# Pre-credited semaphores in place of zero-valued waits, across the attention, residual and expert phases

A Trainium2 kernel in raw Bass, reviewed for correctness before it was run.

## The reference

~~~python
import numpy as np
import jax
import jax.numpy as jnp
def _softmax(x, axis=-1):
    return jax.nn.softmax(x, axis=axis)
def _gelu(x):
    return jax.nn.gelu(x, approximate=True)
def _silu(x):
    return jax.nn.silu(x)
def _sigmoid(x):
    return jax.nn.sigmoid(x)
def _layernorm(x, axis=-1, eps=1e-05):
    m = jnp.mean(x, axis=axis, keepdims=True)
    v = jnp.var(x, axis=axis, keepdims=True)
    return (x - m) / jnp.sqrt(v + eps)
def _scatter_add(tgt, idx, src, axis=0):
    return tgt.at[idx].add(src)
def _segment_sum(src, seg, n):
    return jax.ops.segment_sum(src, seg, n)
kernel_name = 'mk_seq_postln_d1_jaxref_r4_d1227e'
def setup_inputs(seed: int=0):
    np.random.seed(seed)
    _w = jnp.asarray
    def _L0_attn_setup():
        import jax, jax.numpy as jnp
        import numpy as np
        import math
        N_HEAD = 16
        N_EMBD = 512
        HEAD_DIM = 128
        N_LAYER = 24
        EPS = 1e-05
        def _get_alibi_slopes(n_heads):
            def pow2(n):
                start = 2 ** (-2 ** (-(math.log2(n) - 3)))
                return [start * start ** i for i in range(n)]
            if math.log2(n_heads).is_integer():
                return pow2(n_heads)
            c = 2 ** math.floor(math.log2(n_heads))
            s = pow2(c)
            extra = _get_alibi_slopes(2 * c)
            return s + extra[0::2][:n_heads - c]
        ALIBI_SLOPES = jnp.asarray(np.array(_get_alibi_slopes(N_HEAD), dtype=np.float32))
        def rmsnorm(x, w, eps=EPS):
            xf = x.astype(jnp.float32)
            out = xf * jax.lax.rsqrt(jnp.mean(xf * xf, axis=-1, keepdims=True) + eps)
            return (out * w.astype(jnp.float32)).astype(x.dtype)
        key = jax.random.key(seed)
        ks = jax.random.split(key, 8)
        B, T, C, H, D = (2, 512, N_EMBD, N_HEAD, HEAD_DIM)
        sc = 1.0 / math.sqrt(C)
        proj_std = 0.5 / math.sqrt(C) / math.sqrt(N_LAYER)
        return {'x': jax.random.normal(ks[0], (B, T, C), jnp.float32), 'Wq': jax.random.normal(ks[1], (C, H * D), jnp.float32) * sc, 'Wk': jax.random.normal(ks[2], (C, H * D), jnp.float32) * sc, 'Wv': jax.random.normal(ks[3], (C, H * D), jnp.float32) * sc, 'Wproj': jax.random.normal(ks[4], (H * D, C), jnp.float32) * proj_std, 'q_rms_w': jnp.ones((D,), jnp.float32), 'k_rms_w': jnp.ones((D,), jnp.float32), 'subln_w': jnp.ones((D,), jnp.float32)}
    _L0_attn_in = _L0_attn_setup()
    def _L0_ffn_setup():
        import jax, jax.numpy as jnp
        import numpy as np
        NUM_EXPERTS = 8
        TOP_K = 2
        key = jax.random.key(seed)
        k1, k2, k3, k4 = jax.random.split(key, 4)
        B, T, C, E, D = (4, 512, 512, NUM_EXPERTS, 512)
        scale = 0.02
        return {'x': jax.random.normal(k1, (B, T, C), dtype=jnp.float32), 'w_router': jax.random.normal(k2, (C, E), dtype=jnp.float32) * scale, 'w_fc': jax.random.normal(k3, (E, C, D), dtype=jnp.float32) * scale, 'w_proj': jax.random.normal(k4, (E, D, C), dtype=jnp.float32) * scale}
    _L0_ffn_in = _L0_ffn_setup()
    _d = {'L0_attn_x': _L0_attn_in['x'], 'L0_attn_Wq': _L0_attn_in['Wq'], 'L0_attn_Wk': _L0_attn_in['Wk'], 'L0_attn_Wv': _L0_attn_in['Wv'], 'L0_attn_Wproj': _L0_attn_in['Wproj'], 'L0_attn_q_rms_w': _L0_attn_in['q_rms_w'], 'L0_attn_k_rms_w': _L0_attn_in['k_rms_w'], 'L0_attn_subln_w': _L0_attn_in['subln_w'], 'L0_ffn_w_router': _L0_ffn_in['w_router'], 'L0_ffn_w_fc': _L0_ffn_in['w_fc'], 'L0_ffn_w_proj': _L0_ffn_in['w_proj']}
    _x0 = _d['L0_attn_x']
    _d['L0_attn_x'] = jax.random.normal(jax.random.fold_in(jax.random.key(seed), 1), (4, 512, 512), dtype=_x0.dtype)
    del _x0
    return _d
def reference(L0_attn_x, L0_attn_Wq, L0_attn_Wk, L0_attn_Wv, L0_attn_Wproj, L0_attn_q_rms_w, L0_attn_k_rms_w, L0_attn_subln_w, L0_ffn_w_router, L0_ffn_w_fc, L0_ffn_w_proj):
    def _L0_attn_ref(x, Wq, Wk, Wv, Wproj, q_rms_w, k_rms_w, subln_w):
        import jax, jax.numpy as jnp
        import numpy as np
        import math
        N_HEAD = 16
        N_EMBD = 512
        HEAD_DIM = 128
        N_LAYER = 24
        EPS = 1e-05
        def _get_alibi_slopes(n_heads):
            def pow2(n):
                start = 2 ** (-2 ** (-(math.log2(n) - 3)))
                return [start * start ** i for i in range(n)]
            if math.log2(n_heads).is_integer():
                return pow2(n_heads)
            c = 2 ** math.floor(math.log2(n_heads))
            s = pow2(c)
            extra = _get_alibi_slopes(2 * c)
            return s + extra[0::2][:n_heads - c]
        ALIBI_SLOPES = jnp.asarray(np.array(_get_alibi_slopes(N_HEAD), dtype=np.float32))
        def rmsnorm(x, w, eps=EPS):
            xf = x.astype(jnp.float32)
            out = xf * jax.lax.rsqrt(jnp.mean(xf * xf, axis=-1, keepdims=True) + eps)
            return (out * w.astype(jnp.float32)).astype(x.dtype)
        B, T, C = x.shape
        H, D = (N_HEAD, HEAD_DIM)
        q = (x @ Wq).reshape(B, T, H, D)
        k = (x @ Wk).reshape(B, T, H, D)
        v = (x @ Wv).reshape(B, T, H, D)
        q = rmsnorm(q, q_rms_w)
        k = rmsnorm(k, k_rms_w)
        idx = jnp.arange(T)
        dist = jnp.maximum(idx[:, None] - idx[None, :], 0).astype(jnp.float32)
        bias = -dist[None, :, :] * ALIBI_SLOPES[:, None, None]
        causal = idx[:, None] >= idx[None, :]
        scale = 1.0 / math.sqrt(D)
        scores = jnp.einsum('bthd,bshd->bhts', q, k) * scale + bias[None]
        scores = jnp.where(causal[None, None], scores, -jnp.inf)
        attn = jax.nn.softmax(scores, axis=-1)
        y = jnp.einsum('bhts,bshd->bhtd', attn, v)
        y = rmsnorm(y, subln_w)
        y = y.transpose(0, 2, 1, 3).reshape(B, T, H * D)
        return y @ Wproj
    def _L0_ffn_ref(x, w_router, w_fc, w_proj):
        import jax, jax.numpy as jnp
        import numpy as np
        NUM_EXPERTS = 8
        TOP_K = 2
        B, T, C = x.shape
        E = w_fc.shape[0]
        x_flat = x.reshape(-1, C)
        N = x_flat.shape[0]
        router_logits = x_flat @ w_router
        top_vals, top_idx = jax.lax.top_k(router_logits, TOP_K)
        probs = jax.nn.softmax(top_vals, axis=-1)
        rows = jnp.arange(N)[:, None]
        w_tok = jnp.zeros((N, E), dtype=x.dtype).at[rows, top_idx].add(probs)
        h = jnp.einsum('nc,ecd->ned', x_flat, w_fc)
        h = jnp.square(jax.nn.relu(h))
        y = jnp.einsum('ned,edc->nec', h, w_proj)
        out = jnp.einsum('nec,ne->nc', y, w_tok)
        return out.reshape(B, T, C)
    x = L0_attn_x
    x = _layernorm(x + _L0_attn_ref(x, L0_attn_Wq, L0_attn_Wk, L0_attn_Wv, L0_attn_Wproj, L0_attn_q_rms_w, L0_attn_k_rms_w, L0_attn_subln_w), axis=-1)
    x = _layernorm(x + _L0_ffn_ref(x, L0_ffn_w_router, L0_ffn_w_fc, L0_ffn_w_proj), axis=-1)
    return x
_drawn_inputs = setup_inputs
def setup_inputs(seed=0):
    import zlib
    import numpy as np
    out = dict(_drawn_inputs(seed))
    spreads = {'L0_attn_q_rms_w': (1.0, 0.2),
     'L0_attn_k_rms_w': (1.0, 0.2),
     'L0_attn_subln_w': (1.0, 0.2)}
    factors = {}
    for name, (base, spread) in spreads.items():
        noise = np.random.default_rng([zlib.crc32(name.encode()), seed]).standard_normal(out[name].shape)
        drawn = base * np.exp(spread * noise) if base else spread * noise
        out[name] = jnp.asarray(drawn.astype(out[name].dtype))
    for name, factor in factors.items():
        out[name] = (out[name] * factor).astype(out[name].dtype)
    return out
~~~

## The kernel before

This version passed the check below.

Parts that the change does not touch are left out, as marked.

~~~python
from contextlib import ExitStack
import numpy as np
import concourse.bass as bass
from concourse import mybir
dt = mybir.dt
F32, F32R = dt.float32, dt.float32r
ALU = mybir.AluOpType
ACT = mybir.ActivationFunctionType
AX = mybir.AxisListType
P = 128
B, T, C = 4, 512, 512
H, D = 16, 128
EPS = 1e-5
NT = B * T // P
TB = T // P
CT = C // P
HG = 4
NHG = H // HG
GW = HG * D
MASKED = 1e30
E = 8
F = 512
FT = F // P
SLOT_TILES = 2 * NT + E
def attention_phase(nc, sem, x_t, wq, wk, wv, qk_w, consts, y_scratch, slots_x):
    ident_d, dist_d, slopes_d = consts
    ctx = ExitStack()
    with ctx:
        def sb(name, shape, dtype=F32):
            return ctx.enter_context(nc.sbuf_tensor(name, shape, dtype))
# ... lines 31 to 44 left out
        kt_lo = sb("kt_lo", [P, 2, HG, T], F32R)
        vs = sb("vs", [P, 2, TB, GW])
        qt_hi = sb("qt_hi", [P, HG, P], F32R)
        qt_lo = sb("qt_lo", [P, HG, P], F32R)
# ... lines 49 to 66 left out
        def ps(name):
            return ctx.enter_context(nc.psum_tensor(name, [P, GW], F32))
# ... lines 69 to 71 left out
        const_loaded = sem("const_loaded")
        x_loaded = [sem("x_loaded0"), sem("x_loaded1")]
        w_loaded = sem("w_loaded")
        w_rounded, w_ready = sem("w_rounded"), sem("w_ready")
# ... lines 76 to 85 left out
        scored, logits_ready, probs_ready = sem("scored"), sem("logits_ready"), sem("probs_ready")
        probs_turned, prob_t_ready = sem("probs_turned"), sem("prob_t_ready")
        y_done = sem("y_done")
        slots_cleared = sem("slots_cleared")
        y_stored = [sem("y_stored0"), sem("y_stored1")]
        set_up, scale_set, biases_set = sem("set_up"), sem("scale_set"), sem("biases_set")
        block = ctx.enter_context(nc.Block())
        its = NHG * B
        RB = 3
        @block.sync
        def _(sp):
            sp.dma_start(ident[:, :], ident_d).then_inc(const_loaded, 16)
            sp.dma_start(dist[:, :], dist_d).then_inc(const_loaded, 16)
            sp.dma_start(slopes[:, :], slopes_d).then_inc(const_loaded, 16)
            sp.dma_start(qkw[:, :], qk_w).then_inc(const_loaded, 16)
            def load_w(rnd, parity):
                hg, c = (rnd // CT) % NHG, rnd % CT
                for m, w in enumerate((wq, wk, wv)):
                    sp.dma_start(w_raw[:, parity, m, :],
                                 w[bass.ds(c * P, P), bass.ds(hg * GW, GW)]).then_inc(w_loaded, 16)
            def load_x(tile, parity):
                sp.dma_start(x_raw[:, parity, :], x_t[tile]).then_inc(x_loaded[parity], 16)
            load_w(0, 0)
            load_x(0, 0)
# ... lines 110 to 117 left out
            sp.dma_start(slots_x.rearrange("(k p) c -> p k c", p=P),
                         zeros[:, :].unsqueeze(1).to_broadcast([P, SLOT_TILES, C])).then_inc(slots_cleared, 16)
            with sp.Fori(0, its) as it:
                sp.wait_ge(w_ready, it * RB + (CT - 1) * RB + 1)
                w_rnd = it + CT
                for m, w in enumerate((wq, wk, wv)):
                    sp.dma_start(w_raw[:, bass.ds(it % 2, 1), m, :],
                                 w[bass.ds((w_rnd % CT) * P, P), bass.ds(((w_rnd // CT) % NHG) * GW, GW)])\
                        .then_inc(w_loaded, 16)
                for i in range(TB):
                    sp.wait_ge(x_ready, it * TB + i + 3)
                    sp.dma_start(x_raw[:, i % 2, :],
                                 x_t[bass.ds((it * TB + i + 4) % NT, 1), :, :].rearrange("o p c -> (o p) c"))\
                        .then_inc(x_loaded[i % 2], 16)
                    sp.wait_ge(y_normed, it * TB + i + 1)
                    sp.dma_start(y_scratch[bass.ds(it * TB + i, 1), :, :].rearrange("o p c -> (o p) c"),
                                 yn[:, i % 2, :]).then_inc(y_stored[i % 2], 16)
            sp.wait_ge(y_normed, its * TB + 1)
            sp.dma_start(y_scratch[its * TB, :, :], yn[:, 0, :]).then_inc(y_stored[0], 16)
            sp.wait_ge(slots_cleared, 16)
            sp.wait_ge(x_loaded[0], 16 * (its * TB // 2 + 2))
            sp.wait_ge(x_loaded[1], 16 * (its * TB // 2 + 2))
            sp.wait_ge(y_stored[0], 16 * (its * TB // 2 + 1))
            sp.wait_ge(y_stored[1], 16 * (its * TB // 2))
        @block.scalar
        def _(act):
            def round_w(m, rnd_parity, hg_parity, c, count):
                act.wait_ge(w_loaded, count)
                nc.scalar.activation(w_hi[:, hg_parity, m, c, :], w_raw[:, rnd_parity, m, :], ACT.Copy)\
                    .then_inc(w_rounded, 1)
            def round_x(parity, count):
                act.wait_ge(x_loaded[parity], count)
                nc.scalar.activation(x_hi[:, parity, :], x_raw[:, parity, :], ACT.Copy).then_inc(x_rounded, 1)
            def square(out, src, projected, count, done):
                act.wait_ge(projected, count)
                nc.scalar.activation(out[:, :], src[:, :], ACT.Square, scale=float(D) ** -0.5).then_inc(done, 1)
            def round_k(parity, i, count):
# ... lines 155 to 178 left out
            nc.scalar.activation(ysq[:, :], y_ps[:, :], ACT.Square, scale=float(D) ** -0.5).then_inc(y_squared, 1)
            with act.Fori(0, its) as it:
                for i in range(TB):
                    n = it * TB + i
                    width = P * (i + 1)
                    now = it % 2
                    nxt, nxt_i = (now, i + 1) if i < TB - 1 else ((it + 1) % 2, 0)
                    def softmax(h):
                        act.wait_ge(logits_ready, n * HG + h + 1)
# ... lines 188 to 197 left out
                    keep_prob_t(0)
                    act.wait_ge(x_loaded[i % 2], it * 32 + 16 * (i // 2 + 2))
                    nc.scalar.activation(x_hi[:, i % 2, :], x_raw[:, i % 2, :], ACT.Copy).then_inc(x_rounded, 1)
                    softmax(1)
                    square(qsq, q_ps, q_projected, n + 2, q_squared)
                    keep_prob_t(1)
                    if i < RB:
                        act.wait_ge(w_loaded, it * 48 + 48 * (CT + 1))
                        nc.scalar.activation(
                            w_hi[:, bass.ds((it // CT + 1) % 2, 1), i, bass.ds(it % CT, 1), :].rearrange("p a b c -> p (a b c)"),
                            w_raw[:, bass.ds(it % 2, 1), i, :].rearrange("p a c -> p (a c)"), ACT.Copy)\
                            .then_inc(w_rounded, 1)
                    softmax(2)
# ... lines 211 to 225 left out
        @block.gpsimd
        def _(pool):
            def rstd(ms, me, r, summed, biased, ready, count, add):
                pool.wait_ge(summed, count)
                nc.gpsimd.tensor_tensor(me, ms, add, ALU.add).then_inc(biased, 1)
                pool.wait_ge(biased, count)
                nc.gpsimd.tensor_tensor(r, me, half[:, :], ALU.pow).then_inc(ready, 1)
            pool.wait_ge(set_up, 5)
            rstd(k_ms, k_me, k_r, k_summed, k_biased, k_rstd, 1, eps[:, :])
            rstd(q_ms, q_me, q_r, q_summed, q_biased, q_rstd, 1, eps[:, :])
            with pool.Fori(0, its) as it:
                for i in range(TB):
                    n = it * TB + i
                    rstd(y_ms, y_me, y_r, y_summed, y_biased, y_rstd, n + 1,
                         sum_eps[:, ((i + 1) % 2) * HG:((i + 1) % 2 + 1) * HG])
                    rstd(k_ms, k_me, k_r, k_summed, k_biased, k_rstd, n + 2, eps[:, :])
                    rstd(q_ms, q_me, q_r, q_summed, q_biased, q_rstd, n + 2, eps[:, :])
            rstd(y_ms, y_me, y_r, y_summed, y_biased, y_rstd, its * TB + 1, sum_eps[:, HG:2 * HG])
        @block.vector
        def _(dve):
# ... lines 246 to 287 left out
            with dve.Fori(0, NHG) as hg:
# ... lines 289 to 291 left out
                dve.wait_ge(biases_set, hg * HG + HG)
                dve.nop(nofuse=True)
                with dve.Fori(0, B) as b:
                    it = hg * B + b
                    for i in range(TB):
                        n = it * TB + i
                        width = P * (i + 1)
                        nxt, nxt_i = (it % 2, i + 1) if i < TB - 1 else ((it + 1) % 2, 0)
                        def logits(h):
                            dve.wait_ge(scored, n * HG + h + 1)
                            dve.nop(nofuse=True)
                            nc.vector.tensor_tensor_reduce(
                                out=logit[:, 0:width], in0=score_ps[:, 0:width],
                                in1=bias[:, h, T - width:T], scale=1.0, scalar=3e38,
                                op0=ALU.add, op1=ALU.min, accum_out=least[:, h:h + 1]).then_inc(logits_ready, 1)
                        logits(0)
                        row_means(ysq, y_ms, y_squared, n + 1, y_summed)
                        dve.wait_ge(y_stored[i % 2], it * 32 + 16 * (i // 2))
                        normalise(yn[:, i % 2, :], y_ps, y_r, y_rstd, n + 1, y_normed)
                        row_means(ksq, k_ms, k_squared, n + 2, k_summed)
                        logits(1)
                        normalise(kn[:, :], k_ps, k_r, k_rstd, n + 2, k_normed)
                        dve.wait_ge(x_rounded, n + 3)
                        nc.vector.tensor_tensor(x_lo[:, i % 2, :], x_raw[:, i % 2, :], x_hi[:, i % 2, :],
                                                ALU.subtract).then_inc(x_ready, 1)
                        row_means(qsq, q_ms, q_squared, n + 2, q_summed)
                        logits(2)
                        normalise(qn[:, :], q_ps, q_r, q_rstd, n + 2, q_normed)
                        dve.wait_ge(k_rounded, n + 2)
# ... lines 321 to 325 left out
                            ALU.subtract).then_inc(k_ready, 1)
                        logits(3)
                        split_q(n + 2)
                        if i < RB:
                            dve.wait_ge(w_rounded, it * RB + CT * RB + i + 1)
                            blk = (slice(None), bass.ds((hg + 1) % 2, 1), i, bass.ds(b, 1), slice(None))
                            nc.vector.tensor_tensor(
                                w_lo[blk].rearrange("p a b c -> p (a b c)"),
                                w_raw[:, bass.ds(it % 2, 1), i, :].rearrange("p a c -> p (a c)"),
                                w_hi[blk].rearrange("p a b c -> p (a b c)"), ALU.subtract).then_inc(w_ready, 1)
            row_means(ysq, y_ms, y_squared, its * TB + 1, y_summed)
            dve.wait_ge(y_stored[0], 16 * (its * TB // 2))
            normalise(yn[:, 0, :], y_ps, y_r, y_rstd, its * TB + 1, y_normed)
        @block.tensor
        def _(pe):
            def project(out, m, x_buf, parity, first=0, last=3 * CT):
                for s in range(first, last):
                    c, part = divmod(s, 3)
                    xs = (x_hi, x_hi, x_lo)[part][:, x_buf, c * P:(c + 1) * P]
                    w = (w_hi, w_lo, w_hi)[part]
                    if isinstance(parity, int):
                        ws = w[:, parity, m, c, :]
                    else:
# ... lines 349 to 365 left out
            turn(qt_ps, qn, q_turned)
            with pe.Fori(0, its) as it:
                for i in range(TB):
                    n = it * TB + i
                    now = it % 2
                    xb = (i + 1) % 2
                    wp = (it // B) % 2 if i < TB - 1 else ((it + 1) // B) % 2
                    width = P * (i + 1)
                    def score(h):
# ... lines 375 to 399 left out
                    pe.wait_ge(x_ready, n + 2)
                    if i == TB - 1:
                        pe.wait_ge(w_ready, it * RB + (CT + 1) * RB)
                    project(k_ps, 1, xb, wp).then_inc(k_projected, 1)
                    turn_probs(0)
# ... lines 405 to 424 left out
def residual_phase(nc, sem, y_scratch, w_proj, subln_w, x_d, ident_d, w_router, x1, logits):
    ctx = ExitStack()
    with ctx:
        def sb(name, shape, dtype=F32):
            return ctx.enter_context(nc.sbuf_tensor(name, shape, dtype))
# ... lines 430 to 448 left out
        def ps(name):
            return ctx.enter_context(nc.psum_tensor(name, [P, C], F32))
# ... lines 451 to 455 left out
        y_loaded = [sem("y_loaded0"), sem("y_loaded1")]
        x_loaded = [sem("xn_loaded0"), sem("xn_loaded1")]
        set_up = sem("p_set_up")
        y_turned, yt_rounded, yt_ready = sem("y_turned"), sem("yt_rounded"), sem("yt_ready")
        projected, summed, stats_done = sem("projected"), sem("res_summed"), sem("stats_done")
        var_ready, var_biased, rstd_ready = sem("var_ready"), sem("var_biased"), sem("rstd_ready")
        x1_ready, x1_turned, x1_t_ready = sem("x1_ready"), sem("x1_turned"), sem("x1_t_ready")
        x1_kept = sem("x1_kept")
        routed, logits_kept = sem("routed"), sem("logits_kept")
        block = ctx.enter_context(nc.Block())
        pairs = NT // 2
        y_tiles = y_scratch[1:1 + NHG * NT, :, :].rearrange("(g t) p c -> t p g c", g=NHG)
        x_tiles = x_d.rearrange("(t p) c -> t p c", p=P)
        wp_tiles = w_proj.rearrange("(g h p) c -> g p h c", h=HG, p=P)
        @block.sync
        def _(sp):
            sp.dma_start(wp_raw[:, 0, :, :], wp_tiles[0]).then_inc(wp_loaded, 16)
            sp.dma_start(y_raw[:, 0, :, :], y_tiles[0]).then_inc(y_loaded[0], 16)
            sp.dma_start(ident[:, :], ident_d).then_inc(const_loaded, 16)
            sp.dma_start(subln[:, :], subln_w).then_inc(const_loaded, 16)
            sp.dma_start(w_r[:, :, :], w_router.rearrange("(c p) e -> p c e", p=P)).then_inc(const_loaded, 16)
            for g in range(1, NHG):
                sp.wait_ge(wp_ready, HG * (g - 1) + 1)
                sp.dma_start(wp_raw[:, g % 2, :, :], wp_tiles[g]).then_inc(wp_loaded, 16)
            sp.dma_start(x_nat[:, 0, :], x_tiles[0]).then_inc(x_loaded[0], 16)
            with sp.Fori(0, pairs) as pair:
                for b in range(2):
                    t = pair * 2 + b
                    sp.wait_ge(y_turned, t * NHG + NHG)
                    if b == 0:
# ... lines 486 to 488 left out
                        sp.wait_ge(summed, t + 1)
                        sp.nop(nofuse=True)
                        sp.dma_start(x_nat[:, 1, :],
                                     x_tiles[bass.ds(t + 1, 1), :, :].rearrange("o p c -> (o p) c"))\
                            .then_inc(x_loaded[1], 16)
                    else:
                        nxt = (t + 1) % NT
# ... lines 496 to 498 left out
                        sp.wait_ge(summed, t + 1)
                        sp.nop(nofuse=True)
                        sp.dma_start(x_nat[:, 0, :],
                                     x_tiles[bass.ds(nxt, 1), :, :].rearrange("o p c -> (o p) c"))\
                            .then_inc(x_loaded[0], 16)
            sp.wait_ge(y_loaded[0], 16 * (pairs + 1))
            sp.wait_ge(x_loaded[0], 16 * (pairs + 1))
        @block.scalar
        def _(act):
            def round_y(buf, g, count):
                act.wait_ge(y_turned, count)
                nc.scalar.activation(yt_hi[:, buf, g, :], turn_ps[g][:, :], ACT.Copy, scale=subln[:, 0:1])\
                    .then_inc(yt_rounded, 1)
            def keep_x1(slot, count):
                act.wait_ge(x1_ready, count)
                out = x1[:, slot, :] if isinstance(slot, int) else \
                    x1[:, bass.ds(slot, 1), :].rearrange("p a c -> p (a c)")
                nc.scalar.activation(out, x1_now[:, :], ACT.Copy).then_inc(x1_kept, 1)
            def keep_x1_t(count):
                act.wait_ge(x1_turned, count)
                nc.scalar.activation(x1_t[:, :], x1_ps[:, :], ACT.Copy).then_inc(x1_t_ready, 1)
            for g in range(NHG):
                act.wait_ge(wp_loaded, 16 * (g + 1))
                for h in range(HG):
                    nc.scalar.activation(wp_hi[:, g * HG + h, :], wp_raw[:, g % 2, h, :], ACT.Copy)\
                        .then_inc(wp_rounded, 1)
            act.wait_ge(const_loaded, 48)
            for g in range(NHG):
                round_y(0, g, g + 1)
            with act.Fori(0, pairs) as pair:
                for b in range(2):
                    t = pair * 2 + b
                    for g in range(NHG):
                        round_y(1 - b, g, (t + 1) * NHG + g + 1)
                        if g == 1:
                            keep_x1(t, t + 1)
                            keep_x1_t(t + 1)
            keep_x1(NT, NT + 1)
            keep_x1_t(NT + 1)
            act.wait_ge(x1_kept, NT + 1)
        @block.gpsimd
        def _(pool):
            def inverse_std(count):
                pool.wait_ge(var_ready, count)
                nc.gpsimd.tensor_tensor(var_eps[:, :], mean_var[:, 1:2], eps[:, :], ALU.add).then_inc(var_biased, 1)
                pool.wait_ge(var_biased, count)
                nc.gpsimd.tensor_tensor(rstd[:, :], var_eps[:, :], half[:, :], ALU.pow).then_inc(rstd_ready, 1)
            pool.wait_ge(set_up, 4)
            with pool.Fori(0, NT + 1) as t:
                inverse_std(t + 1)
        @block.vector
        def _(dve):
            def split_y(buf, g, count):
                dve.wait_ge(yt_rounded, count)
                nc.vector.scalar_tensor_tensor(yt_lo[:, buf, g, :], turn_ps[g][:, :], subln[:, 0:1],
                                               yt_hi[:, buf, g, :], ALU.mult, ALU.subtract).then_inc(yt_ready, 1)
            def add_residual(buf, count):
                nc.vector.tensor_tensor(res[:, :], out_ps[buf][:, :], x_nat[:, buf, :], ALU.add).then_inc(summed, 1)
                dve.wait_ge(summed, count)
                nc.vector.bn_stats(stats[:, :], res[:, :]).then_inc(stats_done, 1)
                dve.wait_ge(stats_done, count)
                dve.nop(nofuse=True)
                nc.vector.bn_aggr(mean_var[:, :], stats[:, :]).then_inc(var_ready, 1)
            def layernorm(count):
                dve.wait_ge(rstd_ready, count)
                dve.wait_ge(x1_kept, count - 1)
                nc.vector.tensor_scalar(x1_now[:, :], res[:, :], mean_var[:, 0:1], rstd[:, 0:1],
                                        ALU.subtract, ALU.mult).then_inc(x1_ready, 1)
            def keep_logits(slot, count):
                dve.wait_ge(routed, count)
                out = logits[:, bass.ds(slot, 1), :].rearrange("p a c -> p (a c)")
                nc.vector.tensor_copy(out, router_ps[:, 0:E]).then_inc(logits_kept, 1)
            nc.vector.memset(half[:, :], -0.5).then_inc(set_up, 1)
            nc.vector.memset(eps[:, :], EPS).then_inc(set_up, 1)
            nc.vector.memset(x_nat[:, 1, :], 0.0).then_inc(set_up, 1)
            nc.vector.memset(out_ps[1][:, :], 0.0).then_inc(set_up, 1)
            for g in range(NHG):
                for h in range(HG):
                    dve.wait_ge(wp_rounded, g * HG + h + 1)
                    nc.vector.tensor_tensor(wp_lo[:, g * HG + h, :], wp_raw[:, g % 2, h, :],
                                            wp_hi[:, g * HG + h, :], ALU.subtract).then_inc(wp_ready, 1)
            dve.wait_ge(const_loaded, 48)
            for g in range(NHG):
                split_y(0, g, g + 1)
            dve.wait_ge(set_up, 4)
            with dve.Fori(0, pairs) as pair:
                for b in range(2):
                    t = pair * 2 + b
                    dve.wait_ge(projected, t)
                    dve.wait_ge(x_loaded[1 - b], pair * 16 + 16 * b)
                    add_residual(1 - b, t + 1)
                    split_y(1 - b, 0, (t + 1) * NHG + 1)
                    layernorm(t + 1)
                    split_y(1 - b, 1, (t + 1) * NHG + 2)
                    split_y(1 - b, 2, (t + 1) * NHG + 3)
                    keep_logits(t, t + 1)
                    split_y(1 - b, 3, (t + 1) * NHG + 4)
            dve.wait_ge(projected, NT)
            dve.wait_ge(x_loaded[1], 16 * pairs)
            add_residual(1, NT + 1)
            layernorm(NT + 1)
            dve.wait_ge(routed, NT + 1)
            nc.vector.tensor_copy(logits[:, NT, :], router_ps[:, 0:E]).then_inc(logits_kept, 1)
            dve.wait_ge(logits_kept, NT + 1)
        @block.tensor
        def _(pe):
            def turn_y(buf, g):
                for h in range(HG):
                    mm = nc.tensor.transpose(turn_ps[g][:, h * P:(h + 1) * P],
                                             y_raw[:, buf, g, h * P:(h + 1) * P], ident[:, :])
                mm.then_inc(y_turned, 1)
            def project(buf, g):
                for h in range(HG):
                    for part in range(3):
                        ys = (yt_hi, yt_hi, yt_lo)[part][:, buf, g, h * P:(h + 1) * P]
                        ws = (wp_hi, wp_lo, wp_hi)[part][:, g * HG + h, :]
                        mm = nc.tensor.matmul(out_ps[buf][:, :], ys, ws, start=(g == h == part == 0),
                                              stop=(g == NHG - 1 and h == HG - 1 and part == 2))
                return mm
            def turn_x1(count):
                pe.wait_ge(x1_ready, count)
                for c in range(CT):
                    mm = nc.tensor.transpose(x1_ps[:, c * P:(c + 1) * P], x1_now[:, c * P:(c + 1) * P], ident[:, :])
                mm.then_inc(x1_turned, 1)
            def route(count):
                pe.wait_ge(x1_t_ready, count)
                pe.wait_ge(logits_kept, count - 1)
                for c in range(CT):
                    mm = nc.tensor.matmul(router_ps[:, 0:E], x1_t[:, c * P:(c + 1) * P], w_r[:, c, :],
                                          start=(c == 0), stop=(c == CT - 1))
                mm.then_inc(routed, 1)
            pe.wait_ge(const_loaded, 48)
            pe.wait_ge(set_up, 4)
            pe.wait_ge(y_loaded[0], 16)
            for g in range(NHG):
                turn_y(0, g)
            pe.wait_ge(wp_ready, H)
            with pe.Fori(0, pairs) as pair:
                for b in range(2):
                    t = pair * 2 + b
                    for g in range(NHG):
                        pe.wait_ge(yt_ready, t * NHG + g + 1)
                        mm = project(b, g)
                        if g == NHG - 1:
                            mm.then_inc(projected, 1)
                        if g == 0:
                            pe.wait_ge(y_loaded[1 - b], pair * 16 + 16 * (b + 1))
                        turn_y(1 - b, g)
                        if g == 1:
# ... lines 648 to 652 left out
def expert_phase(nc, sem, x1, logits, w_fc, w_down, moe_consts, ident_d, slots_x, slots_y, out_d):
    before_d, experts_d, floors_d, restart_d, tiles_d = moe_consts
    ctx = ExitStack()
    with ctx:
        def sb(name, shape, dtype=F32):
            return ctx.enter_context(nc.sbuf_tensor(name, shape, dtype))
        WT = CT + FT
# ... lines 660 to 700 left out
        GB = 2
# ... lines 702 to 709 left out
        def ps(name):
            return ctx.enter_context(nc.psum_tensor(name, [P, C], F32))
# ... lines 712 to 721 left out
        xs_turned, xt_rounded, xt_ready = sem("xs_turned"), sem("xt_rounded"), sem("xt_ready")
        up_done, relu_done, hid_ready = sem("up_done"), sem("relu_done"), sem("hid_ready")
        hid_turned, ht_rounded, ht_ready = sem("hid_turned"), sem("ht_rounded"), sem("ht_ready")
        down_done, yo_ready = sem("down_done"), sem("yo_ready")
        yo_stored = [sem("yo_stored0"), sem("yo_stored1")]
        gathered = [sem(f"gathered{b}") for b in range(GB)]
        acc_done, summed, stats_done = sem("acc_done"), sem("e_summed"), sem("e_stats_done")
        var_ready, var_biased, rstd_ready = sem("e_var_ready"), sem("e_var_biased"), sem("e_rstd_ready")
        fin_ready = sem("fin_ready")
        fin_stored = [sem("fin_stored0"), sem("fin_stored1")]
        block = ctx.enter_context(nc.Block())
        pairs = SLOT_TILES // 2
        x_slots = slots_x.rearrange("(k p) c -> k p c", p=P)
        y_slots = slots_y.rearrange("(k p) c -> k p c", p=P)
        out_tiles = out_d.rearrange("(t p) c -> t p c", p=P)
        @block.sync
        def _(sp):
            for dst, src in ((ident, ident_d), (before, before_d), (experts, experts_d), (floors, floors_d),
                             (restart, restart_d), (tiles, tiles_d)):
                sp.dma_start(dst[:, :], src).then_inc(const_loaded, 16)
            sp.wait_ge(dispatched, 16 * 2 * NT)
            sp.dma_start(xs[:, 0, :], x_slots[0]).then_inc(xs_loaded[0], 16)
            sp.dma_start(xs[:, 1, :], x_slots[1]).then_inc(xs_loaded[1], 16)
            with sp.Fori(0, pairs) as pair:
                for b in range(2):
                    k = pair * 2 + b
                    sp.wait_ge(xs_turned, k + 1)
                    sp.dma_start(xs[:, b, :], x_slots[bass.ds((k + 2) % SLOT_TILES, 1), :, :]
                                 .rearrange("o p c -> (o p) c")).then_inc(xs_loaded[b], 16)
                    sp.wait_ge(yo_ready, k + 1)
                    sp.dma_start(y_slots[bass.ds(k, 1), :, :].rearrange("o p c -> (o p) c"), yo[:, b, :])\
                        .then_inc(yo_stored[b], 16)
            with sp.Fori(0, NT // 2) as pair:
                for b in range(2):
                    sp.wait_ge(fin_ready, pair * 2 + b + 1)
                    sp.dma_start(out_tiles[bass.ds(pair * 2 + b, 1), :, :].rearrange("o p c -> (o p) c"),
                                 fin[:, b, :]).then_inc(fin_stored[b], 16)
            for b in range(2):
                sp.wait_ge(xs_loaded[b], 16 * (pairs + 1))
                sp.wait_ge(yo_stored[b], 16 * pairs)
                sp.wait_ge(fin_stored[b], 16 * (NT // 2))
        @block.gpsimd
        def _(pool):
            def load_weights(e, first):
                parity = e % 2
                for m, w in enumerate((w_fc, w_down)):
                    if first:
                        src = w[e].rearrange("(c p) f -> p c f", p=P)
                        hi = w_hi[:, parity, m * CT:(m + 1) * CT, :]
                    else:
                        src = w[bass.ds(e, 1), :, :].rearrange("o (c p) f -> (o p) c f", p=P)
                        hi = w_hi[:, bass.ds(parity, 1), m * CT:(m + 1) * CT, :].rearrange("p o c f -> p (o c) f")
                    pool.dma_start(hi, src).then_inc(we_loaded, 16)
                    pool.dma_start(w_raw[:, m * CT:(m + 1) * CT, :], src).then_inc(we_loaded, 16)
            def split_weights(e, first):
                pool.wait_ge(we_loaded, 64 * e + 64)
                for s in range(WT):
                    if first:
# ... lines 780 to 783 left out
                    op.then_inc(we_split, 1)
                pool.wait_ge(we_split, WT * e + WT)
            load_weights(0, True)
            split_weights(0, True)
            load_weights(1, True)
            pool.wait_ge(slots_known, 2)
            for t in range(NT):
                for j in range(2):
                    pool.indirect_dma_start(slots_x, bass.IndirectOffsetOnAxis(ap=slot[:, j, t:t + 1], axis=0),
                                            x1[:, t + 1, :], None).then_inc(dispatched, 16)
            split_weights(1, True)
            with pool.Fori(2, E) as e:
                end = pool.value_load(end_i[0:1, bass.ds(e - 2, 1)], min_val=1, max_val=SLOT_TILES)
                pool.wait_ge(down_done, end)
                load_weights(e, False)
                split_weights(e, False)
            for b in range(2):
                pool.wait_ge(yo_stored[b], 16 * pairs)
            def gather(t):
                if t >= GB:
                    pool.wait_ge(summed, t - GB + 1)
                for j in range(2):
                    pool.indirect_dma_start(got[j][:, t % GB, :], None, slots_y,
                                            bass.IndirectOffsetOnAxis(ap=slot[:, j, t:t + 1], axis=0))\
                        .then_inc(gathered[t % GB], 16)
            gather(0)
            for t in range(NT):
                if t + 1 < NT:
                    gather(t + 1)
                pool.wait_ge(var_ready, t + 1)
                nc.gpsimd.tensor_tensor(var_eps[:, :], mean_var[:, 1:2], eps[:, :], ALU.add).then_inc(var_biased, 1)
                pool.wait_ge(var_biased, t + 1)
                nc.gpsimd.tensor_tensor(rstd[:, :], var_eps[:, :], half[:, :], ALU.pow).then_inc(rstd_ready, 1)
        @block.scalar
        def _(act):
            act.wait_ge(gap_ready, 1)
            nc.scalar.activation(gate[:, 1, :], gap[:, :], ACT.Exp).then_inc(gap_exp, 1)
            def round_x(b, count):
                act.wait_ge(xs_turned, count)
                nc.scalar.activation(xt_hi[:, b, :], xt_ps[b][:, :], ACT.Copy).then_inc(xt_rounded, 1)
            def rectify(b, count):
                act.wait_ge(up_done, count)
                act.wait_ge(hid_ready, count - 1)
                nc.scalar.activation(relu[:, :], h_ps[b][:, :], ACT.Relu).then_inc(relu_done, 1)
            round_x(0, 1)
            rectify(0, 1)
            round_x(1, 2)
            with act.Fori(0, pairs) as pair:
                for b in range(2):
                    k = pair * 2 + b
                    act.wait_ge(hid_turned, k + 1)
                    nc.scalar.activation(ht_hi[:, b, :], ht_ps[b][:, :], ACT.Copy).then_inc(ht_rounded, 1)
                    round_x(b, k + 3)
                    rectify(1 - b, k + 2)
                    act.wait_ge(down_done, k + 1)
                    act.wait_ge(yo_stored[b], pair * 16)
                    nc.scalar.activation(yo[:, b, :], ye_ps[b][:, :], ACT.Copy).then_inc(yo_ready, 1)
        @block.vector
        def _(dve):
            steps = [0]
            def then(op):
                steps[0] += 1
                op.then_inc(step, 1)
                dve.wait_ge(step, steps[0])
            nc.vector.memset(half[:, :], -0.5).then_inc(set_up, 1)
            nc.vector.memset(eps[:, :], EPS).then_inc(set_up, 1)
            nc.vector.memset(owner[:, :], E - 1).then_inc(set_up, 1)
# ... lines 851 to 903 left out
            def square(b, count):
                dve.wait_ge(relu_done, count)
                nc.vector.tensor_tensor(hid[:, b, :], relu[:, :], relu[:, :], ALU.mult).then_inc(hid_ready, 1)
            split_x(0, 1)
            square(0, 1)
            split_x(1, 2)
            with dve.Fori(0, pairs) as pair:
                for b in range(2):
                    k = pair * 2 + b
                    dve.wait_ge(ht_rounded, k + 1)
                    nc.vector.tensor_tensor(ht_lo[:, b, :], ht_ps[b][:, :], ht_hi[:, b, :], ALU.subtract)\
# ... lines 915 to 935 left out
        def _(pe):
# ... lines 937 to 939 left out
            flat = both[:, :, :].rearrange("p t e -> p (t e)")
            nc.tensor.matmul(rank_ps[:, 0:P], before[:, :], flat, start=True, stop=True)
            nc.tensor.matmul(total_ps[:, 0:P], ones[:, :], flat, start=True, stop=True).then_inc(ranked, 1)
            pe.wait_ge(slots_known, 3)
            def turn_x(b, loaded):
# ... lines 945 to 965 left out
            with pe.Fori(0, pairs) as pair:
                for b in range(2):
                    k = pair * 2 + b
                    pe.wait_ge(hid_ready, k + 1)
                    for c in range(FT):
                        mm = nc.tensor.transpose(ht_ps[b][:, c * P:(c + 1) * P], hid[:, b, c * P:(c + 1) * P], ident[:, :])
                    mm.then_inc(hid_turned, 1)
                    turn_x(b, pair * 16 + 32)
                    up(1 - b, load_owner(k + 1), k + 2)
                    e = load_owner(k)
                    pe.wait_ge(ht_ready, k + 1)
                    pe.wait_ge(yo_ready, k)
                    times(ye_ps[b], b, ht_hi, ht_lo, e % 2, CT).then_inc(down_done, 1)
def build(nc, a, out_d):
    y_scratch = nc.dram_tensor("y_scratch", [NHG * NT + 1, P, GW], F32).ap()
    slots_x = nc.dram_tensor("slots_x", [SLOT_TILES * P, C], F32).ap()
    slots_y = nc.dram_tensor("slots_y", [SLOT_TILES * P, C], F32).ap()
    ctx = ExitStack()
    with ctx:
        def sem(name):
            return ctx.enter_context(nc.semaphore(name))
        attention_phase(nc, sem, a["x_t"], a["Wq"], a["Wk"], a["Wv"], a["qk_w"],
                        (a["ident"], a["dist"], a["slopes"]), y_scratch, slots_x)
        x1 = ctx.enter_context(nc.sbuf_tensor("x1", [P, NT + 1, C], F32))
        logits = ctx.enter_context(nc.sbuf_tensor("logits", [P, NT + 1, E], F32))
# ... lines 991 to 994 left out
def layout(inputs):
# ... lines 996 to 1002 left out
    return {
# ... lines 1004 to 1013 left out
        "experts": rows(np.tile(np.arange(E), NT)),
        "floors": rows(np.tile(np.concatenate([[-1], P * np.arange(1, NT)]), E)),
        "restart": rows(np.tile(np.concatenate([[0], np.ones(NT - 1)]), E)),
        "tiles": rows(np.repeat(np.arange(SLOT_TILES), E)),
    }
def kernel(**inputs):
# ... lines 1020 to 1023 left out
    aps = {n: nc.dram_tensor(f"in_{n}", v.shape, F32, kind="ExternalInput").ap() for n, v in arrays.items()}
    out_d = nc.dram_tensor("out", [B * T, C], F32, kind="ExternalOutput").ap()
# ... lines 1026 to 1029 left out
~~~

## The change

The kernel has several back-pressure waits whose first trip asked a semaphore for zero. This version gives each of those semaphores one unit of credit at the start of its block, from a nop on the engine that later increments it or issues its DMA. Every wait on such a semaphore is raised by the same unit, so each wait asks for a positive value. The first `rectify` drops its zero wait on `hid_ready` instead, because its count is known in Python.

~~~diff
--- before.py
+++ after.py
@@ -93,8 +93,10 @@
         its = NHG * B
         RB = 3
         @block.sync
         def _(sp):
+            for b in range(2):
+                sp.nop(nofuse=True).then_inc(y_stored[b], 16)
             sp.dma_start(ident[:, :], ident_d).then_inc(const_loaded, 16)
             sp.dma_start(dist[:, :], dist_d).then_inc(const_loaded, 16)
             sp.dma_start(slopes[:, :], slopes_d).then_inc(const_loaded, 16)
             sp.dma_start(qkw[:, :], qk_w).then_inc(const_loaded, 16)
@@ -136,10 +138,10 @@
             sp.dma_start(y_scratch[its * TB, :, :], yn[:, 0, :]).then_inc(y_stored[0], 16)
             sp.wait_ge(slots_cleared, 16)
             sp.wait_ge(x_loaded[0], 16 * (its * TB // 2 + 2))
             sp.wait_ge(x_loaded[1], 16 * (its * TB // 2 + 2))
-            sp.wait_ge(y_stored[0], 16 * (its * TB // 2 + 1))
-            sp.wait_ge(y_stored[1], 16 * (its * TB // 2))
+            sp.wait_ge(y_stored[0], 16 * (its * TB // 2 + 2))
+            sp.wait_ge(y_stored[1], 16 * (its * TB // 2 + 1))
         @block.scalar
         def _(act):
             def round_w(m, rnd_parity, hg_parity, c, count):
                 act.wait_ge(w_loaded, count)
@@ -305,9 +307,9 @@
                                 in1=bias[:, h, T - width:T], scale=1.0, scalar=3e38,
                                 op0=ALU.add, op1=ALU.min, accum_out=least[:, h:h + 1]).then_inc(logits_ready, 1)
                         logits(0)
                         row_means(ysq, y_ms, y_squared, n + 1, y_summed)
-                        dve.wait_ge(y_stored[i % 2], it * 32 + 16 * (i // 2))
+                        dve.wait_ge(y_stored[i % 2], it * 32 + 16 * (i // 2 + 1))
                         normalise(yn[:, i % 2, :], y_ps, y_r, y_rstd, n + 1, y_normed)
                         row_means(ksq, k_ms, k_squared, n + 2, k_summed)
                         logits(1)
                         normalise(kn[:, :], k_ps, k_r, k_rstd, n + 2, k_normed)
@@ -333,9 +335,9 @@
                                 w_lo[blk].rearrange("p a b c -> p (a b c)"),
                                 w_raw[:, bass.ds(it % 2, 1), i, :].rearrange("p a c -> p (a c)"),
                                 w_hi[blk].rearrange("p a b c -> p (a b c)"), ALU.subtract).then_inc(w_ready, 1)
             row_means(ysq, y_ms, y_squared, its * TB + 1, y_summed)
-            dve.wait_ge(y_stored[0], 16 * (its * TB // 2))
+            dve.wait_ge(y_stored[0], 16 * (its * TB // 2 + 1))
             normalise(yn[:, 0, :], y_ps, y_r, y_rstd, its * TB + 1, y_normed)
         @block.tensor
         def _(pe):
             def project(out, m, x_buf, parity, first=0, last=3 * CT):
@@ -468,8 +470,9 @@
         x_tiles = x_d.rearrange("(t p) c -> t p c", p=P)
         wp_tiles = w_proj.rearrange("(g h p) c -> g p h c", h=HG, p=P)
         @block.sync
         def _(sp):
+            sp.nop(nofuse=True).then_inc(x_loaded[1], 16)
             sp.dma_start(wp_raw[:, 0, :, :], wp_tiles[0]).then_inc(wp_loaded, 16)
             sp.dma_start(y_raw[:, 0, :, :], y_tiles[0]).then_inc(y_loaded[0], 16)
             sp.dma_start(ident[:, :], ident_d).then_inc(const_loaded, 16)
             sp.dma_start(subln[:, :], subln_w).then_inc(const_loaded, 16)
@@ -516,8 +519,9 @@
                 nc.scalar.activation(out, x1_now[:, :], ACT.Copy).then_inc(x1_kept, 1)
             def keep_x1_t(count):
                 act.wait_ge(x1_turned, count)
                 nc.scalar.activation(x1_t[:, :], x1_ps[:, :], ACT.Copy).then_inc(x1_t_ready, 1)
+            act.nop(nofuse=True).then_inc(x1_kept, 1)
             for g in range(NHG):
                 act.wait_ge(wp_loaded, 16 * (g + 1))
                 for h in range(HG):
                     nc.scalar.activation(wp_hi[:, g * HG + h, :], wp_raw[:, g % 2, h, :], ACT.Copy)\
@@ -534,9 +538,9 @@
                             keep_x1(t, t + 1)
                             keep_x1_t(t + 1)
             keep_x1(NT, NT + 1)
             keep_x1_t(NT + 1)
-            act.wait_ge(x1_kept, NT + 1)
+            act.wait_ge(x1_kept, NT + 2)
         @block.gpsimd
         def _(pool):
             def inverse_std(count):
                 pool.wait_ge(var_ready, count)
@@ -560,17 +564,18 @@
                 dve.nop(nofuse=True)
                 nc.vector.bn_aggr(mean_var[:, :], stats[:, :]).then_inc(var_ready, 1)
             def layernorm(count):
                 dve.wait_ge(rstd_ready, count)
-                dve.wait_ge(x1_kept, count - 1)
+                dve.wait_ge(x1_kept, count)
                 nc.vector.tensor_scalar(x1_now[:, :], res[:, :], mean_var[:, 0:1], rstd[:, 0:1],
                                         ALU.subtract, ALU.mult).then_inc(x1_ready, 1)
             def keep_logits(slot, count):
                 dve.wait_ge(routed, count)
                 out = logits[:, bass.ds(slot, 1), :].rearrange("p a c -> p (a c)")
                 nc.vector.tensor_copy(out, router_ps[:, 0:E]).then_inc(logits_kept, 1)
             nc.vector.memset(half[:, :], -0.5).then_inc(set_up, 1)
             nc.vector.memset(eps[:, :], EPS).then_inc(set_up, 1)
+            dve.nop(nofuse=True).then_inc(logits_kept, 1)
             nc.vector.memset(x_nat[:, 1, :], 0.0).then_inc(set_up, 1)
             nc.vector.memset(out_ps[1][:, :], 0.0).then_inc(set_up, 1)
             for g in range(NHG):
                 for h in range(HG):
@@ -583,24 +588,24 @@
             dve.wait_ge(set_up, 4)
             with dve.Fori(0, pairs) as pair:
                 for b in range(2):
                     t = pair * 2 + b
-                    dve.wait_ge(projected, t)
-                    dve.wait_ge(x_loaded[1 - b], pair * 16 + 16 * b)
+                    dve.wait_ge(projected, t + 1)
+                    dve.wait_ge(x_loaded[1 - b], pair * 16 + 16)
                     add_residual(1 - b, t + 1)
                     split_y(1 - b, 0, (t + 1) * NHG + 1)
                     layernorm(t + 1)
                     split_y(1 - b, 1, (t + 1) * NHG + 2)
                     split_y(1 - b, 2, (t + 1) * NHG + 3)
                     keep_logits(t, t + 1)
                     split_y(1 - b, 3, (t + 1) * NHG + 4)
-            dve.wait_ge(projected, NT)
-            dve.wait_ge(x_loaded[1], 16 * pairs)
+            dve.wait_ge(projected, NT + 1)
+            dve.wait_ge(x_loaded[1], 16 * (pairs + 1))
             add_residual(1, NT + 1)
             layernorm(NT + 1)
             dve.wait_ge(routed, NT + 1)
             nc.vector.tensor_copy(logits[:, NT, :], router_ps[:, 0:E]).then_inc(logits_kept, 1)
-            dve.wait_ge(logits_kept, NT + 1)
+            dve.wait_ge(logits_kept, NT + 2)
         @block.tensor
         def _(pe):
             def turn_y(buf, g):
                 for h in range(HG):
@@ -621,13 +626,14 @@
                     mm = nc.tensor.transpose(x1_ps[:, c * P:(c + 1) * P], x1_now[:, c * P:(c + 1) * P], ident[:, :])
                 mm.then_inc(x1_turned, 1)
             def route(count):
                 pe.wait_ge(x1_t_ready, count)
-                pe.wait_ge(logits_kept, count - 1)
+                pe.wait_ge(logits_kept, count)
                 for c in range(CT):
                     mm = nc.tensor.matmul(router_ps[:, 0:E], x1_t[:, c * P:(c + 1) * P], w_r[:, c, :],
                                           start=(c == 0), stop=(c == CT - 1))
                 mm.then_inc(routed, 1)
+            pe.nop(nofuse=True).then_inc(projected, 1)
             pe.wait_ge(const_loaded, 48)
             pe.wait_ge(set_up, 4)
             pe.wait_ge(y_loaded[0], 16)
             for g in range(NHG):
@@ -735,8 +741,10 @@
         y_slots = slots_y.rearrange("(k p) c -> k p c", p=P)
         out_tiles = out_d.rearrange("(t p) c -> t p c", p=P)
         @block.sync
         def _(sp):
+            for b in range(2):
+                sp.nop(nofuse=True).then_inc(yo_stored[b], 16)
             for dst, src in ((ident, ident_d), (before, before_d), (experts, experts_d), (floors, floors_d),
                              (restart, restart_d), (tiles, tiles_d)):
                 sp.dma_start(dst[:, :], src).then_inc(const_loaded, 16)
             sp.wait_ge(dispatched, 16 * 2 * NT)
@@ -747,9 +755,9 @@
                     k = pair * 2 + b
                     sp.wait_ge(xs_turned, k + 1)
                     sp.dma_start(xs[:, b, :], x_slots[bass.ds((k + 2) % SLOT_TILES, 1), :, :]
                                  .rearrange("o p c -> (o p) c")).then_inc(xs_loaded[b], 16)
-                    sp.wait_ge(yo_ready, k + 1)
+                    sp.wait_ge(yo_ready, k + 2)
                     sp.dma_start(y_slots[bass.ds(k, 1), :, :].rearrange("o p c -> (o p) c"), yo[:, b, :])\
                         .then_inc(yo_stored[b], 16)
             with sp.Fori(0, NT // 2) as pair:
                 for b in range(2):
@@ -757,9 +765,9 @@
                     sp.dma_start(out_tiles[bass.ds(pair * 2 + b, 1), :, :].rearrange("o p c -> (o p) c"),
                                  fin[:, b, :]).then_inc(fin_stored[b], 16)
             for b in range(2):
                 sp.wait_ge(xs_loaded[b], 16 * (pairs + 1))
-                sp.wait_ge(yo_stored[b], 16 * pairs)
+                sp.wait_ge(yo_stored[b], 16 * (pairs + 1))
                 sp.wait_ge(fin_stored[b], 16 * (NT // 2))
         @block.gpsimd
         def _(pool):
             def load_weights(e, first):
@@ -797,9 +805,9 @@
                 pool.wait_ge(down_done, end)
                 load_weights(e, False)
                 split_weights(e, False)
             for b in range(2):
-                pool.wait_ge(yo_stored[b], 16 * pairs)
+                pool.wait_ge(yo_stored[b], 16 * (pairs + 1))
             def gather(t):
                 if t >= GB:
                     pool.wait_ge(summed, t - GB + 1)
                 for j in range(2):
@@ -815,16 +823,18 @@
                 pool.wait_ge(var_biased, t + 1)
                 nc.gpsimd.tensor_tensor(rstd[:, :], var_eps[:, :], half[:, :], ALU.pow).then_inc(rstd_ready, 1)
         @block.scalar
         def _(act):
+            act.nop(nofuse=True).then_inc(yo_ready, 1)
             act.wait_ge(gap_ready, 1)
             nc.scalar.activation(gate[:, 1, :], gap[:, :], ACT.Exp).then_inc(gap_exp, 1)
             def round_x(b, count):
                 act.wait_ge(xs_turned, count)
                 nc.scalar.activation(xt_hi[:, b, :], xt_ps[b][:, :], ACT.Copy).then_inc(xt_rounded, 1)
             def rectify(b, count):
                 act.wait_ge(up_done, count)
-                act.wait_ge(hid_ready, count - 1)
+                if not isinstance(count, int):
+                    act.wait_ge(hid_ready, count - 1)
                 nc.scalar.activation(relu[:, :], h_ps[b][:, :], ACT.Relu).then_inc(relu_done, 1)
             round_x(0, 1)
             rectify(0, 1)
             round_x(1, 2)
@@ -835,9 +845,9 @@
                     nc.scalar.activation(ht_hi[:, b, :], ht_ps[b][:, :], ACT.Copy).then_inc(ht_rounded, 1)
                     round_x(b, k + 3)
                     rectify(1 - b, k + 2)
                     act.wait_ge(down_done, k + 1)
-                    act.wait_ge(yo_stored[b], pair * 16)
+                    act.wait_ge(yo_stored[b], pair * 16 + 16)
                     nc.scalar.activation(yo[:, b, :], ye_ps[b][:, :], ACT.Copy).then_inc(yo_ready, 1)
         @block.vector
         def _(dve):
             steps = [0]
@@ -973,9 +983,9 @@
                     turn_x(b, pair * 16 + 32)
                     up(1 - b, load_owner(k + 1), k + 2)
                     e = load_owner(k)
                     pe.wait_ge(ht_ready, k + 1)
-                    pe.wait_ge(yo_ready, k)
+                    pe.wait_ge(yo_ready, k + 1)
                     times(ye_ps[b], b, ht_hi, ht_lo, e % 2, CT).then_inc(down_done, 1)
 def build(nc, a, out_d):
     y_scratch = nc.dram_tensor("y_scratch", [NHG * NT + 1, P, GW], F32).ap()
     slots_x = nc.dram_tensor("slots_x", [SLOT_TILES * P, C], F32).ap()
~~~

## The check

The check is the build for the chip, then a run in the instruction-level simulator with its race detector on. The run must end, and the outputs must be finite and agree with the reference within bounds. The ways it can end:

A. it passes
B. a data race: two accesses to the same memory (SBUF, PSUM or DRAM) that nothing orders, a PSUM bank conflict among them
C. a semaphore race: a wait that different increments can meet, or an increment or clear that is not ordered with a wait and can change what the wait sees
D. deadlock or hang: instructions wait on each other for ever, whether the build finds the cycle, the simulator stops, or the run times out
E. NaN or inf turns up in an output or on the way
F. wrong values: finite, but they differ from the reference by more than the check allows
G. a read of memory that was never written or still holds another tile's data, or an access out of bounds
H. the build refuses the kernel: no space, an operand or instruction that the hardware rules do not allow, or a check of the builder such as low-precision accumulation
I. the chip stops the program with an error

## The review, before the run

The dataflow and memory are unchanged; only semaphore arithmetic moves. The checks are that every waiter on a credited semaphore moved by the same amount, and that the credit cannot be confused with a real increment.

**`y_stored`.** SP adds 16 to each.
- DVE waits `it * 32 + 16 * (i // 2 + 1)`. At it=0, i=0 and i=1 the value is 16, met by the nop. At i=2 it is 32, the nop plus the store of i=0.
- The store that raises the count is issued only after `y_normed`, which follows DVE's wait, so the credit and the DMA cannot be swapped.
- With its=16 and TB=4, `y_stored[0]` ends at 16 + 32·16 + 16 = 544 = 16·34, and `y_stored[1]` at 528 = 16·33. Both final SP waits match. DVE's last wait, 16·33 on `y_stored[0]`, is the nop plus 32 stores.

**Residual `x_loaded[1]`.**
- At b=0 the wait is `pair * 16 + 16`, the nop plus `pair` loads. The next load is issued after `summed`, so after the reader.
- At b=1 it waits on the uncredited `x_loaded[0]`, whose old value was already `pair * 16 + 16`.
- The final `16 * (pairs + 1)` is 144, the nop plus eight loads.

**`projected`.** The PE nop gives 1. DVE at t needs t+1, the nop plus t projections; the end needs NT+1 = 17. This is the one credit whose first real increment can land before DVE reaches its first wait, because `project(0, …)` depends only on the prologue `split_y`. An early increment cannot weaken the protection. At t=0 DVE reads `out_ps[1]`, which it memset itself. PE writes that bank again only after `yt_ready` reaches 5, and the fifth increment follows `add_residual`. The nop precedes the matmul in the same stream, so the second increment cannot take the place of the first.

**`x1_kept`.** The ACT nop gives 1. `layernorm(count)` waits `count`; the total is 1 + 17 = 18 = NT+2. `keep_x1(0, 1)` follows `x1_ready`, so the first wait is met by the credit alone.

**`logits_kept`.** The DVE nop gives 1. `route(count)` waits `count`, and the final wait is NT+2 = 18. `keep_logits` follows `routed`, so the order is forced.

**`yo_ready`.** The ACT nop gives 1. PE waits k+1 and SP waits k+2. SP still stores only after copy k: the nop plus k+1 copies.

**`yo_stored`.** SP gives 16. ACT waits `pair * 16 + 16`; SP and Pool end on `16 * (pairs + 1)`. With 40 slot tiles, pairs=20, so the total is 16 + 320 = 336. The gathers from `slots_y` still start after every store.

**`hid_ready`.** Only `rectify(0, 1)` in the prologue has an integer count, where the old wait asked for 0. In the loop `k + 2` is a register expression, as `keep_x1` already assumes in its `isinstance(slot, int)` test, so the wait for k+1 stays.

**The nops.** The Trainium skill's PSUM page warns that a nop's increment says nothing about completion of earlier engine work. Here it stands for no work. `nofuse=True` keeps each nop separate. No credit waits on anything in its block, so none adds a cycle.

**Least trusted place.** `sp.nop(nofuse=True).then_inc(y_stored[b], 16)`, and its twins on `x_loaded[1]` and `yo_stored`, put an engine increment of 16 on a DMA semaphore. The skill's DMA page says such a semaphore should be dedicated and zero at first DMA use. A builder or race detector enforcing that would object. In this code the credit comes earlier in SP's own stream, and each first DMA also follows the wait the credit satisfies. The order is therefore provable and the multiples of 16 hold.

Operands, shapes, PSUM use and numerics are untouched. Expression counts per loop hardly change, so register pressure is a small concern.

A 0.82, B 0.02, C 0.06, D 0.03, E 0.005, F 0.01, G 0.01, H 0.04, I 0.005

Forecast: A

## The result

The version passed the check.

## Which parts matter

Each of these was run through the same check:

- the change without its part at lines 97 to 309 (from `sp.dma_start(ident[:, :], ident_d).then_inc(const_loaded, 16)`) of the kernel before: deadlocked ("DeadlockException: Deadlock detected! / simulate(): machine quiescent with 5 timeline(s) still parked — deadlock: /   core 0 I-1029: parked on SemWait { wait: SyncWait { sync_type: semaphore, id: 140, ant_name: Some("y_stored0"), wait_mode: sem_ge_imm, wait_value: Some(528), wait_reg: None }, receive_overhead_ns: 11 }")
- the change without its part at lines 564 to 597 (from `dve.wait_ge(x1_kept, count - 1)`) of the kernel before: deadlocked ("DeadlockException: Deadlock detected! / simulate(): machine quiescent with 24 timeline(s) still parked — deadlock: /   core 0 I-1982: parked on SemWait { wait: SyncWait { sync_type: semaphore, id: 154, ant_name: Some("y_turned"), wait_mode: sem_ge_reg, wait_value: None, wait_reg: Some("Activation_tmp_1979") }, receive_overhead_ns: 8 }")
- the change without its part at lines 739 to 801 (from `for dst, src in ((ident, ident_d), (before, before_d), (experts, exper`) of the kernel before: read memory that it had not written, or went out of bounds ("RuntimeError: Attempt to read data for sbuf tensor yo (id: 98) accessed memory that's potentially conflicting with /   - yt_lo (line 431, ")

## Why

The dataflow is unchanged. The version holds because each credited semaphore starts one unit higher and every shown wait on it rose by that unit. It also holds because no wait can mistake the credit for a real increment.

**`y_stored`.** SP's nops add 16 to each. DVE waits `it * 32 + 16 * (i // 2 + 1)`. The first waits on either parity are for 16, met by the nop alone. At i=2 of the first trip the wait is for 32, the nop plus the i=0 store. SP issues a store only after `y_normed`, which DVE raises after that wait, so each parity has at most one store in flight.

The run without lines 97 to 309 shows the cost of a half-done edit. It drops the nops but keeps the later `dve.wait_ge(y_stored[0], 16 * (its * TB // 2 + 1))`, which is 528. The loop supplies 32 stores, or 512. In code order that DVE wait precedes the `normalise` that raises `y_normed` to 65. SP's `sp.wait_ge(y_normed, its * TB + 1)` precedes the 33rd store. DVE waits for a store SP issues only after DVE moves on. The tool printed `y_stored0` and 528.

**`logits_kept`.** `route` waits `count` before the matmul that raises `routed`. `keep_logits` waits for `routed` before its copy raises `logits_kept`. DVE's nop is the only increment outside that circle.

The run without lines 564 to 597 drops this nop and keeps the raised wait in `route`. PE then stands before its first `routed` increment, and DVE cannot pass its first `keep_logits`. The printed line is an Activation wait on `y_turned`, which PE feeds. The call site of `route` is left out, so that PE is the root comes from the shown code, not from the message.

**`yo_ready` and `yo_stored`.** ACT's nop credits `yo_ready`. PE rose to `k + 1` and SP to `k + 2`, so SP stores `yo` only after copy k.

The run without lines 739 to 801 keeps ACT's nop and puts SP's wait back to `k + 1`. At k=0 the nop alone meets it, and SP stores `yo[:, 0, :]` before any copy. In that variant the `yo_stored` nops are gone too, so ACT's first copy waits for that very store; the early read is certain. The tool reported a read of `yo` in memory conflicting with `yt_lo`, a tensor of the residual phase.

**`x_loaded[1]`, `projected`, `x1_kept`.** These rest on counts:
- `x_loaded[1]` ends at 144, the nop plus eight loads.
- `projected` ends at 17, the nop plus 16.
- `x1_kept` ends at 18, the nop plus 17.

Had `projected` kept its old wait beside the credit, from t=1 on that wait would let DVE through one projection early. By the shown code DVE's read of `out_ps` would still follow the projection: the `split_y` for g=3 that DVE issues before it needs, through `yt_rounded`, the `y_turned` increment of a transpose that PE issues after that projection, and PE's matmuls complete in issue order. That variant alone is not run; the second left-out run contains it but stops in its first trip.

**What is not settled.** Each left-out part bundles several edits, so no single wait is tested alone. In all three runs one half of a credit and its waits is missing. The full version passed build, simulator and race detector, so none of them objected to an SP nop adding 16 to a semaphore that DMAs also raise.

## On a chip

The Trainium skill's page "DMA: Bandwidth & Descriptors" says a DMA semaphore must be 0 at its first DMA use. `y_stored`, `x_loaded[1]` and `yo_stored` stand at 16 then, by the code. Whether a chip run minds this is not run.

## The review in hindsight

The forecast was right. The deciding step was to count every waiter on each credited semaphore, above all "PE waits k+1 and SP waits k+2" and "DVE's last wait, 16·33 on `y_stored[0]`, is the nop plus 32 stores". Two of the three left-out runs break at these pairings: one parks at 528, another lets SP read `yo` one step early.

The doubt about a nop adding 16 to a DMA semaphore was placed well and, as far as a semaphore race goes, closed by order in the code: the first DMA follows the wait that the credit satisfies. The pass agrees.

One statement went further than the shown code. The review calls `projected` the one credit whose first real increment can land before DVE's first wait, because `project(0, …)` needs only the prologue `split_y`. PE's loop has an `if g == 1:` whose body is left out and which comes before the g=3 matmul that carries the increment. That body may order the two. The conclusion did not depend on it, since the nop precedes the matmul in PE's own stream.

## What to carry to other kernels

When a semaphore gets an initial credit, list every waiter on every engine and raise each by the same unit, final waits after the loops included. A raised wait without its credit deadlocked here, and a credit without its raised wait let a DMA read a buffer before it was written. Check also that the first real increment cannot take the credit's place: look for the wait on the credit in the chain that leads to that increment, or for the nop earlier in the same engine's stream.
